# A change to a kernel

A Trainium2 kernel in raw Bass. Each change is traced through the code before it is run; then its result is given, and at the end why.

## The inputs

From the reference program:

~~~python
kernel_name = 'mk_early_fusion_embed_d1_tok_img1024_r4_210c10'
~~~

The reference program's inputs, by name, type and shape:

~~~text
x: float32 [16, 1, 256, 256]
x_txt: int32 [16, 77]
L0_txt_weight: float32 [50257, 256]
L0_attn_Wq: float32 [256, 256]
L0_attn_bq: float32 [256]
L0_attn_Wk: float32 [256, 256]
L0_attn_bk: float32 [256]
L0_attn_Wv: float32 [256, 256]
L0_attn_bv: float32 [256]
L0_attn_Wo: float32 [256, 256]
L0_attn_bo: float32 [256]
L0_attn_pos_bias: float32 [16, 128, 128]
L0_ffn_gate_w: float32 [8, 256]
L0_ffn_w1: float32 [8, 256, 512]
L0_ffn_w2: float32 [8, 512, 256]
L0_ffn_w3: float32 [8, 256, 512]
~~~

## The kernel

This version passes the check below. Parts that the changes do not touch are left out, as marked.

~~~python
from contextlib import ExitStack
import concourse.bass as bass
from concourse import mybir
F32 = mybir.dt.float32
BF16 = mybir.dt.bfloat16
I32 = mybir.dt.int32
U32 = mybir.dt.uint32
ALU = mybir.AluOpType
ACT = mybir.ActivationFunctionType
AX = mybir.AxisListType
P = 128
B, IMG, D = 16, 256, 256
TXT = 77
S = IMG + TXT
H, HD = 16, 16
WIN, STRIDE = 128, 64
STARTS = [i * STRIDE for i in range((S - WIN) // STRIDE + 1)] + [S - WIN]
NW = len(STARTS)
GH = 4
NG = H // GH
G = NW * NG
C = D // P
TILES = [(0, P), (P, P), (2 * P, TXT)]
NT = len(TILES)
Q_SLOTS = (0, 1, 2, 0, 1, 0)
K_SLOTS = (0, 0, 0, 1, 1, 2)
KROWS = HD * len(Q_SLOTS)
VW = 48
VCOLS = H // 2 * VW
SCALE = float(HD) ** -0.5
EPS = 1e-5
E, K, HID = 8, 2, 512
HC = HID // P
TOKENS = B * S
REGION = TOKENS + P
ROW = D + 2
MT = TOKENS * K // P + E
RING = 4
BIG = 3.0e38
def group_heads(g):
    return [8 * (g // 2) + g % 2 + 2 * i for i in range(GH)]
def build(nc, x, x_txt, table, Wq, bq, Wk, bk, Wv, bv, Wo, bo, pos_bias, gate_wT, w1, w2, w3, use, out):
    ctx = ExitStack()
    with ctx:
        def sb(name, shape, dt=F32):
            return ctx.enter_context(nc.sbuf_tensor(name, shape, dt))
        def pb(name, shape):
            return ctx.enter_context(nc.psum_tensor(name, shape, F32))
        def sem(name):
            return ctx.enter_context(nc.semaphore(name))
        slots_dram = nc.dram_tensor("expert_slots", [E * REGION + P, ROW], F32, kind="Internal").ap()
        parts_dram = nc.dram_tensor("qk_parts", [2, D, 3, S], BF16, kind="Internal").ap()
        LOADS = 16 * 12
        STACK_IN = 16 * 2 * len(Q_SLOTS)
# ... lines 55 to 75 left out
        before = sb("before", [P, P], BF16)
# ... lines 77 to 83 left out
        x_here = sb("x_here", [P, 2, IMG + 1])
        x_below = sb("x_below", [P, 2, IMG + 1])
        diag = sb("diag", [P, 2, IMG])
        anti = sb("anti", [P, 2, IMG])
# ... lines 88 to 96 left out
        xT = sb("xT", [P, C, S])
        qk = sb("qk", [P, 2 * C, S])
        rest = sb("rest", [P, C, S])
        parts = sb("parts", [P, 2 * C, 3, S], BF16)
# ... lines 101 to 108 left out
        ctxT = sb("ctxT", [P, C, S])
# ... lines 110 to 113 left out
        x2T = rest
# ... lines 115 to 155 left out
        m_bank = pb("m_bank", [P, 2, 512])
# ... lines 157 to 164 left out
        x_in = sem("x_in")
        idx_in = sem("idx_in")
        text_in = sem("text_in")
        diffs_ready = sem("diffs_ready")
        conv_step = sem("conv_step")
        image_ready = sem("image_ready")
# ... lines 171 to 177 left out
        xT_done = sem("xT_done")
        xT_ready = sem("xT_ready")
        qk_done = sem("qk_done")
        qk_ready = sem("qk_ready")
        part1_ready = sem("part1_ready")
        rest_ready = sem("rest_ready")
        part2_ready = sem("part2_ready")
        part3_ready = sem("part3_ready")
        parts_out = sem("parts_out")
        stack_in = sem("stack_in")
        v_done = sem("v_done")
        v_ready = sem("v_ready")
# ... lines 190 to 202 left out
        ctx_zero = sem("ctx_zero")
        ctx_added = sem("ctx_added")
        wo_done = sem("wo_done")
# ... lines 206 to 210 left out
        x2T_done = sem("x2T_done")
        x2T_ready = sem("x2T_ready")
        gate_done = sem("gate_done")
        gate_ready = sem("gate_ready")
        logits_done = sem("logits_done")
# ... lines 216 to 246 left out
        PEEL_END = B + 1
        def wait_apart(eng, semaphore, value):
            eng.wait_ge(semaphore, value)
            if not isinstance(value, int):
                eng.sem_inc(passed, 1)
        def run_steps(eng, step):
            for b in (-2, -1, 0):
                step(b, b % 2)
            with eng.Fori(0, 6) as i:
                step(i * 2 + 1, 1)
                step(i * 2 + 2, 0)
            for b in range(13, PEEL_END):
                step(b, b % 2)
        def run_tiles(eng, step):
            for t in range(RING):
                step(t, t)
            with eng.Fori(1, MT // RING) as i:
                for r in range(RING):
                    step(i * RING + r, r)
            for t in range(MT // RING * RING, MT):
                step(t, t % RING)
        def later(t, n):
            return not isinstance(t, int) or t >= n
        def has(b):
            if not isinstance(b, int):
                return True, True, True, True
            return 0 <= b < B, 1 <= b <= B, 0 <= b + 1 < B, 0 <= b + 2 < B
        @block.sync
        def _(sp):
            def load_weights():
                for dst, src in ((wq_sb, Wq), (wk_sb, Wk), (wv_sb, Wv), (wo_sb, Wo)):
                    sp.dma_start(dst[:, :, :], src.rearrange("(c p) n -> p c n", p=P)).then_inc(weights_in, 16)
                sp.dma_start(gate_sb[:, :, :], gate_wT.rearrange("(c p) n -> p c n", p=P)).then_inc(weights_in, 16)
                for dst, src in ((bq_col, bq), (bk_col, bk)):
                    for c in range(C):
                        sp.dma_start(dst[:, c:c + 1], src[c * P:(c + 1) * P].rearrange("(p a) -> p a", a=1))\
                                .then_inc(weights_in, 16)
                sp.dma_start(bv_row[:, :], bv.partition_broadcast(P)).then_inc(weights_in, 16)
                sp.dma_start(bo_row[:, :], bo.partition_broadcast(P)).then_inc(weights_in, 16)
                sp.dma_start(inv_use[:, :], use).then_inc(weights_in, 16)
# ... lines 287 to 306 left out
                def store_h2():
                    b0, hr = b - 1, h_res[1 - par]
                    wait_apart(sp, h2_ready, b0 * 2 + 2)
                    if isinstance(b, int):
                        dst = out[b0 * S:(b0 + 1) * S, :]
                    else:
                        dst = out[bass.ds(b0 * S, S), :]
                    sp.dma_start(dst[0:IMG, :].rearrange("(j p) n -> p j n", p=P), hr[:, 0:2, :]).then_inc(h2_stored, 16)
                    sp.dma_start(dst[IMG:S, :], hr[0:TXT, 2, :]).then_inc(h2_stored, 16)
# ... lines 316 to 357 left out
            def load_tile(t, r):
                row = sp.value_load(row_tab[0:1, bass.ds(t, 1)], min_val=0, max_val=E * REGION)
                if later(t, RING):
                    wait_apart(sp, y_added, (t - RING) * 16 + 16)
                sp.dma_start(g_rows[r], slots_dram[bass.ds(row, P), :]).then_inc(slot_in[r], 16)
# ... lines 363 to 365 left out
        def _(pool):
# ... lines 367 to 392 left out
            NEWTON = 3
            ROOT = 2 + 4 * NEWTON
            def inverse_root(moments, rstd, chain, b, done):
                first = b * (ROOT - 1)
                pool.tensor_scalar(var_eps[:, :], moments[:, :, 1], EPS, None, ALU.add).then_inc(chain, 1)
                wait_apart(pool, chain, first + 1)
                pool.tensor_scalar(rstd[:, :].bitcast(I32), var_eps[:, :].bitcast(I32), -0.5, float(0x5F3759DF),
                                   ALU.mult, ALU.add).then_inc(chain, 1)
                for i in range(NEWTON):
                    pool.wait_ge(chain, first + 2 + 4 * i)
                    pool.tensor_tensor(root_tmp[:, :], rstd[:, :], rstd[:, :], ALU.mult).then_inc(chain, 1)
                    pool.wait_ge(chain, first + 3 + 4 * i)
                    pool.tensor_tensor(root_tmp[:, :], root_tmp[:, :], var_eps[:, :], ALU.mult).then_inc(chain, 1)
                    wait_apart(pool, chain, first + 4 + 4 * i)
                    pool.tensor_scalar(root_tmp[:, :], root_tmp[:, :], -0.5, 1.5, ALU.mult, ALU.add).then_inc(chain, 1)
                    pool.wait_ge(chain, first + 5 + 4 * i)
                    ins = pool.tensor_tensor(rstd[:, :], rstd[:, :], root_tmp[:, :], ALU.mult)
                    ins.then_inc(chain if i < NEWTON - 1 else done, 1)
            def step(b, par):
                att, tail, proj, inp = has(b)
                known = isinstance(b, int)
                for k in range(G):
                    if inp and k == 2:
                        b2 = b + 2
                        pool.wait_ge(x_in, b2 * 64 + 64)
                        if not known or b2 >= 1:
                            pool.wait_ge(image_ready, b2)
                        pool.tensor_tensor(diag[:, :, :], x_here[:, :, 0:IMG], x_below[:, :, 1:IMG + 1],
                                           ALU.subtract).then_inc(diffs_ready, 1)
                        pool.tensor_tensor(anti[:, :, :], x_below[:, :, 0:IMG], x_here[:, :, 1:IMG + 1],
                                           ALU.subtract).then_inc(diffs_ready, 1)
                    if proj and k in (6, 10):
                        n, b1 = (0, b + 1) if k == 6 else (1, b + 1)
                        pool.wait_ge(part2_ready, b1 * 2 + n + 1)
                        pool.tensor_tensor(parts[:, 2 * n:2 * n + 2, 2, :], rest[:, :, :],
                                           parts[:, 2 * n:2 * n + 2, 1, :], ALU.subtract).then_inc(part3_ready, 1)
                    if proj and k in (3, 6):
                        n, b1 = (0, b + 1) if k == 3 else (1, b + 1)
                        pool.wait_ge(part1_ready, b1 * 2 + n + 1)
                        if n == 1 or not known or b1 >= 1:
                            pool.wait_ge(part3_ready, b1 * 2 + n)
                        if n == 0 and (not known or b1 >= 3):
                            pool.wait_ge(gate_done, b1 - 2)
                        pool.tensor_tensor(rest[:, :, :], qk[:, 2 * n:2 * n + 2, :], parts[:, 2 * n:2 * n + 2, 0, :],
                                           ALU.subtract).then_inc(rest_ready, 1)
                    v = (k - 5) // NG
                    if (k - 5) % NG == 3 and ((att and v >= 0) or (tail and v < 0)):
                        wv = b * NW + v
                        w = v % NW
                        pool.wait_ge(head_ready, wv + 1)
                        pool.wait_ge(ctx_zero, b + 1 if v >= 0 else b)
                        if w > 0:
                            pool.wait_ge(ctx_added, wv)
                        view = ctxT[:, :, STARTS[w]:STARTS[w] + WIN]
                        pool.tensor_tensor(view, view, head_out[:, (par + v) % 2, :].rearrange("p (c q) -> p c q", c=C),
                                           ALU.add).then_inc(ctx_added, 1)
                    if att and k == 7:
                        if not known or b >= 1:
                            wait_apart(pool, wo_done, b * 2)
                        pool.memset(ctxT[:, :, :], 0.0).then_inc(ctx_zero, 1)
                    if proj and k == 12:
                        b1 = b + 1
                        if known and b1 == 0:
                            pool.wait_ge(weights_in, LOADS)
                        pool.wait_ge(image_ready, b1 + 1)
                        pool.wait_ge(text_in, b1 * 16 + 16)
                        if not known or b1 >= 2:
                            pool.wait_ge(h2_stored, (b1 - 1) * 32)
                            pool.wait_ge(rows0_ready, (b1 - 1) * 3)
                        pool.tensor_tensor(h_res[1 - par][:, :, :], h_in[:, :, :],
                                           bo_row[:, :].unsqueeze(1).to_broadcast([P, NT, D]), ALU.add)\
                            .then_inc(res_ready, 1)
                    if inp and k == 12:
                        b2 = b + 2
                        pool.wait_ge(idx_in, b2 * 16 + 16)
                        if not known or b2 >= 1:
                            pool.wait_ge(res_ready, b2)
                            wait_apart(pool, xn_ready, b2 * 3)
                        pool.indirect_dma_start(h_in[0:TXT, 2, :], None, table,
                                                bass.IndirectOffsetOnAxis(text_idx[0:TXT, 0:1], 0)).then_inc(text_in, 16)
                    if inp and k == 16:
                        if not known or b + 2 >= 1:
                            pool.wait_ge(xn_ready, b * 3 + 6)
                        wait_apart(pool, ln1_step, b * 6 + 18)
                        inverse_root(moments1, rstd1, root1_step, b + 2, rstd1_ready)
                    if tail and k == 9:
                        if not known or b >= 2:
                            pool.wait_ge(rows0_ready, b * 3 - 3)
                        wait_apart(pool, ln2_step, b * 6)
                        inverse_root(moments2, rstd2, root2_step, b - 1, rstd2_ready)
                    if tail and k == 13:
                        b0 = b - 1
                        pool.wait_ge(rows0_ready, b0 * 3 + 3)
                        if not known or b0 >= 1:
# ... lines 487 to 500 left out
            def add_tile(t, r):
                pool.wait_ge(y_ready, t + 1)
                if later(t, 1):
                    wait_apart(pool, y_added, t * 16)
                pool.indirect_dma_start(out[:, :],
                                        bass.IndirectOffsetOnAxis(g_rows[r][:, D + 1:D + 2].bitcast(I32), 0),
                                        y_sb[r], None, compute_op=ALU.add).then_inc(y_added, 16)
# ... lines 508 to 511 left out
        def _(act):
            act.wait_ge(prep_done, 1)
            def step(b, par):
                att, tail, proj, inp = has(b)
                known = isinstance(b, int)
                for k in range(G):
# ... lines 518 to 541 left out
                    if (k - 4) % NG == 3 and ((att and v >= 0) or (tail and v < 0)):
                        act.wait_ge(weightT_done, b * NW + v + 1)
                        if not known or b * NW + v >= 1:
                            act.wait_ge(head_ready, b * NW + v)
                        act.activation(weightT[:, :], o_bank[:, (par + v) % 2, C * WIN:2 * C * WIN], ACT.Copy)\
                            .then_inc(weightT_ready, 1)
                    if proj and k in (2, 4):
                        b1, n = b + 1, k // 2 - 1
                        for c in range(C):
                            act.wait_ge(qk_done, b1 * 4 + 2 * n + c + 1)
                            if not known or b1 >= 1:
                                act.wait_ge(rest_ready, b1 * 2)
                            act.activation(qk[:, 2 * n + c, :], m_bank[:, c, 0:S], ACT.Identity,
                                           bias=(bq_col if n == 0 else bk_col)[:, c:c + 1],
                                           scale=(-SCALE if n == 0 else 1.0)).then_inc(qk_ready, 1)
                    if tail and k == 14:
                        act.wait_ge(gate_done, b)
                        if proj:
                            act.wait_ge(v_done, b * 2 + 4)
                        act.activation(gateT, m_bank[0:E, 0, 0:S], ACT.Copy).then_inc(gate_ready, 1)
                    if tail and k == 17:
                        act.wait_ge(below_ready, b)
                        if not known or b >= 2:
                            act.wait_ge(payload_ready, (b - 1) * 4)
                        act.activation(score_e[:, :, :], below_best[:, :, :], ACT.Exp).then_inc(score_e_ready, 1)
            run_steps(act, step)
            def gxT_tile(t, par):
                act.wait_ge(gxT_done, t + 1)
                if later(t, 2):
                    act.wait_ge(up_done, t - 1)
                act.activation(gxT[par], m_bank[:, 0, 0:D], ACT.Copy).then_inc(gxT_ready, 1)
            def tile_step(t, r):
                act.wait_ge(w1_done, t + 1)
                if later(t, 2):
                    act.wait_ge(hidT_done, t - 1)
                act.activation(hid[r % 2], s_bank[:, r % 2, :], ACT.Silu).then_inc(silu_ready, 1)
                if not isinstance(t, int) or t + 1 < MT:
                    gxT_tile(t + 1, 1 - r % 2)
# ... lines 580 to 582 left out
        def _(dve):
# ... lines 584 to 594 left out
            def moments_of(src, stats, moments, b, chain):
                for j in range(NT):
                    dve.bn_stats(stats[:, j, :], src[:, j, :]).then_inc(chain, 1)
                for j in range(NT):
                    wait_apart(dve, chain, b * 6 + 1 + j)
                    dve.bn_aggr(moments[:, j, :], stats[:, j, :]).then_inc(chain, 1)
            def normalise(src, moments, rstd, dst, done):
                for j in range(NT):
                    dve.tensor_scalar(dst(j), src[:, j, :], moments[:, j, 0:1], rstd[:, j:j + 1],
                                      ALU.subtract, ALU.mult).then_inc(done, 1)
            RS = 8
            PS = 3
            def step(b, par):
# ... lines 608 to 616 left out
                for k in range(G):
# ... lines 618 to 643 left out
                    if (k - 5) % NG == 3 and ((att and v >= 0) or (tail and v < 0)):
                        wv, vp = b * NW + v, (par + v) % 2
                        dve.wait_ge(weightT_ready, wv + 1)
                        if not known or wv >= 2:
                            dve.wait_ge(ctx_added, wv - 1)
                        dve.tensor_tensor(head_out[:, vp, :], o_bank[:, vp, 0:C * WIN], weightT[:, :], ALU.mult)\
                            .then_inc(head_ready, 1)
                    if proj and k == 0:
                        b1 = b + 1
                        dve.wait_ge(xT_done, b1 + 1)
                        if not known or b1 >= 1:
                            dve.wait_ge(v_done, b1 * 2)
                        if not known or b1 >= 3:
                            dve.wait_ge(logits_done, b1 - 2)
                        dve.tensor_copy(xT[:, :, :], m_bank[:, :, 0:S]).then_inc(xT_ready, 1)
                    if tail and k == 12:
                        dve.wait_ge(x2T_done, b)
                        if proj:
                            dve.wait_ge(part3_ready, b * 2 + 4)
                        dve.tensor_copy(x2T[:, :, :], m_bank[:, :, 0:S]).then_inc(x2T_ready, 1)
                    if proj and k in (3, 5):
                        n, b1 = (k - 3) // 2, b + 1
                        dve.wait_ge(qk_ready, b1 * 4 + 2 * n + 2)
                        if not known or b1 >= 1:
                            dve.wait_ge(parts_out, b1 * 32)
                        dve.tensor_copy(parts[:, 2 * n:2 * n + 2, 0, :], qk[:, 2 * n:2 * n + 2, :])\
                            .then_inc(part1_ready, 1)
                    if proj and k in (6, 10):
                        n, b1 = (0, b + 1) if k == 6 else (1, b + 1)
                        dve.wait_ge(rest_ready, b1 * 2 + n + 1)
                        dve.tensor_copy(parts[:, 2 * n:2 * n + 2, 1, :], rest[:, :, :]).then_inc(part2_ready, 1)
                    if proj and k == 6:
                        b1, vt = b + 1, v_win[1 - par]
                        if not known or b1 >= 2:
                            dve.wait_ge(pv_done, (b1 - 1) * G)
                        for n, w in enumerate((0, 2, 4)):
                            dve.wait_ge(v_done, b1 * 2 + 1 + n // 2)
                            cols = vt[:, w, :].rearrange("p (t a e) -> p t a e", a=3, e=HD)[:, :, 0:3:2, :]
                            src = m_bank[:, n // 2, (n % 2) * D:(n % 2) * D + D]
                            dve.tensor_tensor(cols, src.rearrange("p (t a e) -> p t a e", a=2, e=HD),
                                              bv_row[:, :].rearrange("p (t a e) -> p t a e", a=2, e=HD),
                                              ALU.add).then_inc(v_ready, 1)
                    if tail and k == 7:
                        b0, hr = b - 1, h_res[1 - par]
                        dve.wait_ge(wo_done, b0 * 2 + 1)
                        dve.wait_ge(res_ready, b0 + 1)
                        dve.tensor_tensor(hr[:, 0:2, :], m_bank[:, 0, :].rearrange("p (j n) -> p j n", j=2),
                                          hr[:, 0:2, :], ALU.add).then_inc(h2_ready, 1)
                        dve.wait_ge(wo_done, b0 * 2 + 2)
                        dve.tensor_tensor(hr[0:TXT, 2, :], m_bank[0:TXT, 1, 0:D], hr[0:TXT, 2, :], ALU.add)\
                            .then_inc(h2_ready, 1)
                    if tail and k == 8:
                        b0, hr = b - 1, h_res[1 - par]
                        dve.wait_ge(h2_ready, b0 * 2 + 2)
                        if not known or b0 >= 1:
                            dve.wait_ge(rows0_ready, b0 * 3)
                            dve.wait_ge(rstd2_ready, b0)
                        moments_of(hr, stats2, moments2, b0, ln2_step)
                    if tail and k == 11:
                        b0, hr = b - 1, h_res[1 - par]
                        dve.wait_ge(rstd2_ready, b0 + 1)
                        if not known or b0 >= 1:
                            dve.wait_ge(scattered, b0 * 96)
                            dve.wait_ge(x2T_done, b0)
                        normalise(hr, moments2, rstd2, lambda j: rows[:, 0, j, 0:D], rows0_ready)
                    if tail and k == 16:
                        b0 = b - 1
                        dve.wait_ge(logits_done, b0 + 1)
                        dve.tensor_copy(logits[:, :, :], m_bank[:, 1, 0:NT * E].rearrange("p (j e) -> p j e", j=NT))\
                            .then_inc(route_step, 1)
# ... lines 714 to 770 left out
                    if inp and k == 4:
                        b2 = b + 2
                        for n, d in enumerate((diag, anti)):
                            bits = d[:, :, :].bitcast(I32)
                            dve.wait_ge(diffs_ready, b2 * 2 + n + 1)
                            dve.tensor_scalar(bits, bits, 0x7FFFFFFF, None, ALU.bitwise_and).then_inc(conv_step, 1)
                    if inp and k == 12:
                        b2 = b + 2
                        dve.wait_ge(conv_step, b2 * 3 + 2)
                        dve.tensor_tensor(diag[:, :, :], diag[:, :, :], anti[:, :, :], ALU.add).then_inc(conv_step, 1)
                    if inp and k == 14:
                        b2 = b + 2
                        dve.wait_ge(conv_step, b2 * 3 + 3)
                        if not known or b2 >= 1:
                            dve.wait_ge(res_ready, b2)
                            dve.wait_ge(xn_ready, b2 * 3)
                        dve.tensor_scalar(h_in[:, 0:2, :], diag[:, :, :], 1.0, 0.0, ALU.min, ALU.max)\
                            .then_inc(image_ready, 1)
                    if inp and k == 15:
                        b2 = b + 2
                        dve.wait_ge(image_ready, b2 + 1)
                        dve.wait_ge(text_in, b2 * 16 + 16)
                        if not known or b2 >= 1:
                            dve.wait_ge(rstd1_ready, b2)
                        moments_of(h_in, stats1, moments1, b2, ln1_step)
                    if inp and k == 18:
                        b2 = b + 2
                        dve.wait_ge(rstd1_ready, b2 + 1)
                        if not known or b2 >= 1:
                            dve.wait_ge(xT_done, b2)
                        normalise(h_in, moments1, rstd1, lambda j: xn[:, j, :], xn_ready)
            run_steps(dve, step)
            steps = [0]
            def link(ins):
                steps[0] += 1
                ins.then_inc(table_step, 1)
                dve.wait_ge(table_step, steps[0])
# ... lines 808 to 833 left out
            def y_tile(t, r):
                dve.wait_ge(y_done, t + 1)
                if later(t, RING):
                    dve.wait_ge(y_added, (t - RING) * 16 + 16)
                dve.wait_ge(slot_in[r], (t - r) * (16 // RING) + 16)
                dve.tensor_scalar(y_sb[r], o_bank[:, 1, 0:D], g_rows[r][:, D:D + 1], None, ALU.mult)\
                    .then_inc(y_ready, 1)
            def tile_step(t, r):
                dve.wait_ge(silu_ready, t + 1)
                dve.wait_ge(up_done, t + 1)
                dve.tensor_tensor(hid[r % 2], hid[r % 2], t_bank[:, r % 2, :], ALU.mult).then_inc(hid_ready, 1)
                if later(t, 1):
                    y_tile(t - 1, (r - 1) % RING)
                dve.wait_ge(hidT_done, t + 1)
                if later(t, 2):
                    dve.wait_ge(y_done, t - 1)
                dve.tensor_copy(hidT[r % 2], o_bank[:, 0, :]).then_inc(hidT_ready, 1)
# ... lines 851 to 854 left out
        def _(pe):
# ... lines 856 to 858 left out
            def step(b, par):
                att, tail, proj, inp = has(b)
                known = isinstance(b, int)
                for k in range(G):
# ... lines 863 to 914 left out
                    if proj and k == 1:
# ... lines 916 to 919 left out
                        for c in range(C):
                            for j, (t0, n) in enumerate(TILES):
                                mm = pe.transpose(m_bank[:, c, t0:t0 + n], xn[0:n, j, c * P:(c + 1) * P], ident[0:n, 0:n])
                        mm.then_inc(xT_done, 1)
                    if proj and k in (2, 4):
                        n = k // 2 - 1
                        wt = wq_sb if n == 0 else wk_sb
                        for c in range(C):
                            if n == 0:
                                pe.wait_ge(xT_ready, b1 + 1)
                            else:
                                pe.wait_ge(qk_ready, b1 * 4 + c + 1)
                            for a in range(C):
                                mm = pe.matmul(m_bank[:, c, 0:S], wt[:, a, c * P:(c + 1) * P], xT[:, a, :],
                                               start=(a == 0), stop=(a == C - 1))
                            mm.then_inc(qk_done, 1)
                    if proj and k == 6:
                        for bank, o, w in ((0, 0, 0), (0, D, 2), (1, 0, 4)):
                            pe.wait_ge(qk_ready, b1 * 4 + 3 + bank)
                            for a in range(C):
                                mm = pe.matmul(m_bank[:, bank, o:o + D], xT[:, a, STARTS[w]:STARTS[w] + WIN],
                                               wv_sb[:, a, :], start=(a == 0), stop=(a == C - 1))
                            if w:
                                mm.then_inc(v_done, 1)
                    b0 = b - 1
                    if tail and k == 8:
                        pe.wait_ge(ctx_added, b0 * NW + NW)
                        if proj:
                            pe.wait_ge(v_ready, b1 * 3 + 3)
                        elif b0 >= 1:
                            pe.wait_ge(prefix_read, b0 * 4)
                            pe.wait_ge(route_step, b0 * 8)
                        for j, (t0, n) in enumerate(TILES):
                            for a in range(C):
                                mm = pe.matmul(m_bank[0:n, j // 2, (j % 2) * D:(j % 2) * D + D], ctxT[:, a, t0:t0 + n],
                                               wo_sb[:, a, :], start=(a == 0), stop=(a == C - 1))
                            if j:
                                mm.then_inc(wo_done, 1)
                    if tail and k == 12:
                        pe.wait_ge(rows0_ready, b0 * 3 + 3)
                        pe.wait_ge(h2_ready, b0 * 2 + 2)
                        for c in range(C):
                            for j, (t0, n) in enumerate(TILES):
                                mm = pe.transpose(m_bank[:, c, t0:t0 + n], rows[0:n, 0, j, c * P:(c + 1) * P],
                                                  ident[0:n, 0:n])
                        mm.then_inc(x2T_done, 1)
                    if tail and k == 14:
                        pe.wait_ge(x2T_ready, b0 + 1)
                        for a in range(C):
                            mm = pe.matmul(m_bank[0:E, 0, 0:S], gate_sb[:, a, :], x2T[:, a, :],
                                           start=(a == 0), stop=(a == C - 1))
                        mm.then_inc(gate_done, 1)
                    if tail and k == 16:
                        wait_apart(pe, gate_ready, b0 + 1)
                        for j, (t0, n) in enumerate(TILES):
                            mm = pe.transpose(m_bank[0:n, 1, j * E:(j + 1) * E], gateT[:, t0:t0 + n], ident[0:E, 0:E])
                        mm.then_inc(logits_done, 1)
                    if tail and k == 19:
                        pe.wait_ge(taken_ready, b0 + 1)
# ... lines 979 to 988 left out
            def gx_tile(t, r):
                pe.wait_ge(slot_in[r], (t - r) * (16 // RING) + 16)
                if later(t, 1):
                    pe.wait_ge(gxT_ready, t)
                for c in range(C):
                    mm = pe.transpose(m_bank[:, 0, c * P:(c + 1) * P], g_rows[r][:, c * P:(c + 1) * P], ident[:, :])
                mm.then_inc(gxT_done, 1)
            def up_tile(t, par):
                e = pe.value_load(exp_tab[0:1, bass.ds(t, 1)], min_val=0, max_val=E - 1)
                pe.wait_ge(gxT_ready, t + 1)
                if later(t, 2):
                    pe.wait_ge(hid_ready, t - 1)
                for bank, wt, done in ((s_bank, w1_sb, w1_done), (t_bank, w3_sb, up_done)):
                    for a in range(C):
                        mm = pe.matmul(bank[:, par, :], gxT[par][:, a * P:(a + 1) * P],
                                       wt[:, bass.ds(e, 1), a, :].rearrange("p o n -> p (o n)"),
                                       start=(a == 0), stop=(a == C - 1))
                    mm.then_inc(done, 1)
# ... lines 1007 to 1030 left out
_INS = ["x", "x_txt", "L0_txt_weight", "L0_attn_Wq", "L0_attn_bq", "L0_attn_Wk", "L0_attn_bk", "L0_attn_Wv",
        "L0_attn_bv", "L0_attn_Wo", "L0_attn_bo", "L0_attn_pos_bias", "L0_ffn_gate_w", "L0_ffn_w1", "L0_ffn_w2",
        "L0_ffn_w3"]
def kernel(**inputs):
# ... lines 1035 to 1040 left out
    for name in _INS:
# ... lines 1042 to 1048 left out
        args.append(nc.dram_tensor(f"in_{name}_dram", a.shape, _mybir.dt.from_np(a.dtype), kind="ExternalInput").ap())
# ... lines 1050 to 1054 left out
    args.append(nc.dram_tensor("counts_dram", counts.shape, _mybir.dt.from_np(counts.dtype), kind="ExternalInput").ap())
    args.append(nc.dram_tensor("out_dram", (TOKENS + P, D), _mybir.dt.float32, kind="ExternalOutput").ap())
# ... lines 1057 to 1060 left out
~~~

## The check

Each version is built for the chip and then run in the instruction-level simulator with its race detector on. The run must end, and the outputs must be finite and agree with the reference within bounds. A version can fail by a data race, a semaphore race, a deadlock, NaN or inf, wrong values, a read of memory that it has not written, or a refusal by the build. The simulator fills memory that was never written with NaN and refuses most reads of bytes that still belong to an earlier tile. The race detector takes semaphore waits and drains, with what follows from them, as order. Queue order serves between TensorE's matmuls and transposes, except in the row-tile case below; on another engine it does not order a compute instruction's write after an earlier compute instruction's read, whatever the distance. It also counts as data races, when nothing orders them, two engines on one PSUM bank and 32-partition quadrant, reads included; two matmuls from different row tiles of one tiling mode into one bank and quadrant; and two Pool instructions in which different Q7 cores both read or both write the same 16 partitions, the cores being counted from each operand's start partition. A wait on an engine's compute instruction covers its earlier compute instructions. Most reads of SBUF or PSUM bytes last written under another tensor's name are refused, padding included.

## Change 1, to the kernel above

~~~diff
--- before.py
+++ after.py
@@ -412,29 +412,6 @@
                 att, tail, proj, inp = has(b)
                 known = isinstance(b, int)
                 for k in range(G):
-                    if inp and k == 2:
-                        b2 = b + 2
-                        pool.wait_ge(x_in, b2 * 64 + 64)
-                        if not known or b2 >= 1:
-                            pool.wait_ge(image_ready, b2)
-                        pool.tensor_tensor(diag[:, :, :], x_here[:, :, 0:IMG], x_below[:, :, 1:IMG + 1],
-                                           ALU.subtract).then_inc(diffs_ready, 1)
-                        pool.tensor_tensor(anti[:, :, :], x_below[:, :, 0:IMG], x_here[:, :, 1:IMG + 1],
-                                           ALU.subtract).then_inc(diffs_ready, 1)
-                    if proj and k in (6, 10):
-                        n, b1 = (0, b + 1) if k == 6 else (1, b + 1)
-                        pool.wait_ge(part2_ready, b1 * 2 + n + 1)
-                        pool.tensor_tensor(parts[:, 2 * n:2 * n + 2, 2, :], rest[:, :, :],
-                                           parts[:, 2 * n:2 * n + 2, 1, :], ALU.subtract).then_inc(part3_ready, 1)
-                    if proj and k in (3, 6):
-                        n, b1 = (0, b + 1) if k == 3 else (1, b + 1)
-                        pool.wait_ge(part1_ready, b1 * 2 + n + 1)
-                        if n == 1 or not known or b1 >= 1:
-                            pool.wait_ge(part3_ready, b1 * 2 + n)
-                        if n == 0 and (not known or b1 >= 3):
-                            pool.wait_ge(gate_done, b1 - 2)
-                        pool.tensor_tensor(rest[:, :, :], qk[:, 2 * n:2 * n + 2, :], parts[:, 2 * n:2 * n + 2, 0, :],
-                                           ALU.subtract).then_inc(rest_ready, 1)
                     v = (k - 5) // NG
                     if (k - 5) % NG == 3 and ((att and v >= 0) or (tail and v < 0)):
                         wv = b * NW + v
@@ -446,11 +423,34 @@
                         view = ctxT[:, :, STARTS[w]:STARTS[w] + WIN]
                         pool.tensor_tensor(view, view, head_out[:, (par + v) % 2, :].rearrange("p (c q) -> p c q", c=C),
                                            ALU.add).then_inc(ctx_added, 1)
-                    if att and k == 7:
+                    if inp and k == 2:
+                        b2 = b + 2
+                        pool.wait_ge(x_in, b2 * 64 + 64)
+                        if not known or b2 >= 1:
+                            pool.wait_ge(image_ready, b2)
+                        pool.tensor_tensor(diag[:, :, :], x_here[:, :, 0:IMG], x_below[:, :, 1:IMG + 1],
+                                           ALU.subtract).then_inc(diffs_ready, 1)
+                        pool.tensor_tensor(anti[:, :, :], x_below[:, :, 0:IMG], x_here[:, :, 1:IMG + 1],
+                                           ALU.subtract).then_inc(diffs_ready, 1)
+                    if proj and k in (6, 9):
+                        n, b1 = (0, b + 1) if k == 6 else (1, b + 1)
+                        pool.wait_ge(part2_ready, b1 * 2 + n + 1)
+                        pool.tensor_tensor(parts[:, 2 * n:2 * n + 2, 2, :], rest[:, :, :],
+                                           parts[:, 2 * n:2 * n + 2, 1, :], ALU.subtract).then_inc(part3_ready, 1)
+                    if proj and k in (4, 7):
+                        n, b1 = (0, b + 1) if k == 4 else (1, b + 1)
+                        pool.wait_ge(part1_ready, b1 * 2 + n + 1)
+                        if n == 1 or not known or b1 >= 1:
+                            pool.wait_ge(part3_ready, b1 * 2 + n)
+                        if n == 0 and (not known or b1 >= 3):
+                            pool.wait_ge(gate_done, b1 - 2)
+                        pool.tensor_tensor(rest[:, :, :], qk[:, 2 * n:2 * n + 2, :], parts[:, 2 * n:2 * n + 2, 0, :],
+                                           ALU.subtract).then_inc(rest_ready, 1)
+                    if att and k == 8:
                         if not known or b >= 1:
                             wait_apart(pool, wo_done, b * 2)
                         pool.memset(ctxT[:, :, :], 0.0).then_inc(ctx_zero, 1)
-                    if proj and k == 12:
+                    if proj and k == 13:
                         b1 = b + 1
                         if known and b1 == 0:
                             pool.wait_ge(weights_in, LOADS)
@@ -462,7 +462,7 @@
                         pool.tensor_tensor(h_res[1 - par][:, :, :], h_in[:, :, :],
                                            bo_row[:, :].unsqueeze(1).to_broadcast([P, NT, D]), ALU.add)\
                             .then_inc(res_ready, 1)
-                    if inp and k == 12:
+                    if inp and k == 13:
                         b2 = b + 2
                         pool.wait_ge(idx_in, b2 * 16 + 16)
                         if not known or b2 >= 1:
@@ -470,17 +470,17 @@
                             wait_apart(pool, xn_ready, b2 * 3)
                         pool.indirect_dma_start(h_in[0:TXT, 2, :], None, table,
                                                 bass.IndirectOffsetOnAxis(text_idx[0:TXT, 0:1], 0)).then_inc(text_in, 16)
-                    if inp and k == 16:
+                    if inp and k == 17:
                         if not known or b + 2 >= 1:
                             pool.wait_ge(xn_ready, b * 3 + 6)
                         wait_apart(pool, ln1_step, b * 6 + 18)
                         inverse_root(moments1, rstd1, root1_step, b + 2, rstd1_ready)
-                    if tail and k == 9:
+                    if tail and k == 10:
                         if not known or b >= 2:
                             pool.wait_ge(rows0_ready, b * 3 - 3)
                         wait_apart(pool, ln2_step, b * 6)
                         inverse_root(moments2, rstd2, root2_step, b - 1, rstd2_ready)
-                    if tail and k == 13:
+                    if tail and k == 14:
                         b0 = b - 1
                         pool.wait_ge(rows0_ready, b0 * 3 + 3)
                         if not known or b0 >= 1:
@@ -545,16 +545,29 @@
                             act.wait_ge(head_ready, b * NW + v)
                         act.activation(weightT[:, :], o_bank[:, (par + v) % 2, C * WIN:2 * C * WIN], ACT.Copy)\
                             .then_inc(weightT_ready, 1)
-                    if proj and k in (2, 4):
+                    if proj and k == 0:
+                        b1 = b + 1
+                        act.wait_ge(xT_done, b1 + 1)
+                        if not known or b1 >= 1:
+                            act.wait_ge(v_done, b1 * 2)
+                        if not known or b1 >= 3:
+                            act.wait_ge(logits_done, b1 - 2)
+                        act.activation(xT[:, :, :], m_bank[:, :, 0:S], ACT.Copy).then_inc(xT_ready, 1)
+                    if proj and k in (2, 3, 4, 5):
                         b1, n = b + 1, k // 2 - 1
-                        for c in range(C):
+                        for c in (k % 2,):
                             act.wait_ge(qk_done, b1 * 4 + 2 * n + c + 1)
                             if not known or b1 >= 1:
                                 act.wait_ge(rest_ready, b1 * 2)
                             act.activation(qk[:, 2 * n + c, :], m_bank[:, c, 0:S], ACT.Identity,
                                            bias=(bq_col if n == 0 else bk_col)[:, c:c + 1],
                                            scale=(-SCALE if n == 0 else 1.0)).then_inc(qk_ready, 1)
-                    if tail and k == 14:
+                    if tail and k == 13:
+                        act.wait_ge(x2T_done, b)
+                        if proj:
+                            act.wait_ge(part3_ready, b * 2 + 4)
+                        act.activation(x2T[:, :, :], m_bank[:, :, 0:S], ACT.Copy).then_inc(x2T_ready, 1)
+                    if tail and k == 15:
                         act.wait_ge(gate_done, b)
                         if proj:
                             act.wait_ge(v_done, b * 2 + 4)
@@ -648,42 +661,29 @@
                             dve.wait_ge(ctx_added, wv - 1)
                         dve.tensor_tensor(head_out[:, vp, :], o_bank[:, vp, 0:C * WIN], weightT[:, :], ALU.mult)\
                             .then_inc(head_ready, 1)
-                    if proj and k == 0:
-                        b1 = b + 1
-                        dve.wait_ge(xT_done, b1 + 1)
-                        if not known or b1 >= 1:
-                            dve.wait_ge(v_done, b1 * 2)
-                        if not known or b1 >= 3:
-                            dve.wait_ge(logits_done, b1 - 2)
-                        dve.tensor_copy(xT[:, :, :], m_bank[:, :, 0:S]).then_inc(xT_ready, 1)
-                    if tail and k == 12:
-                        dve.wait_ge(x2T_done, b)
-                        if proj:
-                            dve.wait_ge(part3_ready, b * 2 + 4)
-                        dve.tensor_copy(x2T[:, :, :], m_bank[:, :, 0:S]).then_inc(x2T_ready, 1)
-                    if proj and k in (3, 5):
-                        n, b1 = (k - 3) // 2, b + 1
+                    if proj and k in (4, 6):
+                        n, b1 = k // 2 - 2, b + 1
                         dve.wait_ge(qk_ready, b1 * 4 + 2 * n + 2)
                         if not known or b1 >= 1:
                             dve.wait_ge(parts_out, b1 * 32)
                         dve.tensor_copy(parts[:, 2 * n:2 * n + 2, 0, :], qk[:, 2 * n:2 * n + 2, :])\
                             .then_inc(part1_ready, 1)
-                    if proj and k in (6, 10):
-                        n, b1 = (0, b + 1) if k == 6 else (1, b + 1)
+                    if proj and k in (5, 8):
+                        n, b1 = (0, b + 1) if k == 5 else (1, b + 1)
                         dve.wait_ge(rest_ready, b1 * 2 + n + 1)
                         dve.tensor_copy(parts[:, 2 * n:2 * n + 2, 1, :], rest[:, :, :]).then_inc(part2_ready, 1)
-                    if proj and k == 6:
+                    if proj and k in (6, 7):
                         b1, vt = b + 1, v_win[1 - par]
-                        if not known or b1 >= 2:
+                        if k == 6 and (not known or b1 >= 2):
                             dve.wait_ge(pv_done, (b1 - 1) * G)
-                        for n, w in enumerate((0, 2, 4)):
+                        for n, w in ((0, 0), (1, 2)) if k == 6 else ((2, 4),):
                             dve.wait_ge(v_done, b1 * 2 + 1 + n // 2)
                             cols = vt[:, w, :].rearrange("p (t a e) -> p t a e", a=3, e=HD)[:, :, 0:3:2, :]
                             src = m_bank[:, n // 2, (n % 2) * D:(n % 2) * D + D]
                             dve.tensor_tensor(cols, src.rearrange("p (t a e) -> p t a e", a=2, e=HD),
                                               bv_row[:, :].rearrange("p (t a e) -> p t a e", a=2, e=HD),
                                               ALU.add).then_inc(v_ready, 1)
-                    if tail and k == 7:
+                    if tail and k == 8:
                         b0, hr = b - 1, h_res[1 - par]
                         dve.wait_ge(wo_done, b0 * 2 + 1)
                         dve.wait_ge(res_ready, b0 + 1)
@@ -692,21 +692,21 @@
                         dve.wait_ge(wo_done, b0 * 2 + 2)
                         dve.tensor_tensor(hr[0:TXT, 2, :], m_bank[0:TXT, 1, 0:D], hr[0:TXT, 2, :], ALU.add)\
                             .then_inc(h2_ready, 1)
-                    if tail and k == 8:
+                    if tail and k == 9:
                         b0, hr = b - 1, h_res[1 - par]
                         dve.wait_ge(h2_ready, b0 * 2 + 2)
                         if not known or b0 >= 1:
                             dve.wait_ge(rows0_ready, b0 * 3)
                             dve.wait_ge(rstd2_ready, b0)
                         moments_of(hr, stats2, moments2, b0, ln2_step)
-                    if tail and k == 11:
+                    if tail and k == 12:
                         b0, hr = b - 1, h_res[1 - par]
                         dve.wait_ge(rstd2_ready, b0 + 1)
                         if not known or b0 >= 1:
                             dve.wait_ge(scattered, b0 * 96)
                             dve.wait_ge(x2T_done, b0)
                         normalise(hr, moments2, rstd2, lambda j: rows[:, 0, j, 0:D], rows0_ready)
-                    if tail and k == 16:
+                    if tail and k == 17:
                         b0 = b - 1
                         dve.wait_ge(logits_done, b0 + 1)
                         dve.tensor_copy(logits[:, :, :], m_bank[:, 1, 0:NT * E].rearrange("p (j e) -> p j e", j=NT))\
@@ -774,11 +774,11 @@
                             bits = d[:, :, :].bitcast(I32)
                             dve.wait_ge(diffs_ready, b2 * 2 + n + 1)
                             dve.tensor_scalar(bits, bits, 0x7FFFFFFF, None, ALU.bitwise_and).then_inc(conv_step, 1)
-                    if inp and k == 12:
+                    if inp and k == 11:
                         b2 = b + 2
                         dve.wait_ge(conv_step, b2 * 3 + 2)
                         dve.tensor_tensor(diag[:, :, :], diag[:, :, :], anti[:, :, :], ALU.add).then_inc(conv_step, 1)
-                    if inp and k == 14:
+                    if inp and k == 15:
                         b2 = b + 2
                         dve.wait_ge(conv_step, b2 * 3 + 3)
                         if not known or b2 >= 1:
@@ -786,14 +786,14 @@
                             dve.wait_ge(xn_ready, b2 * 3)
                         dve.tensor_scalar(h_in[:, 0:2, :], diag[:, :, :], 1.0, 0.0, ALU.min, ALU.max)\
                             .then_inc(image_ready, 1)
-                    if inp and k == 15:
+                    if inp and k == 16:
                         b2 = b + 2
                         dve.wait_ge(image_ready, b2 + 1)
                         dve.wait_ge(text_in, b2 * 16 + 16)
                         if not known or b2 >= 1:
                             dve.wait_ge(rstd1_ready, b2)
                         moments_of(h_in, stats1, moments1, b2, ln1_step)
-                    if inp and k == 18:
+                    if inp and k == 19:
                         b2 = b + 2
                         dve.wait_ge(rstd1_ready, b2 + 1)
                         if not known or b2 >= 1:
@@ -921,10 +921,10 @@
                             for j, (t0, n) in enumerate(TILES):
                                 mm = pe.transpose(m_bank[:, c, t0:t0 + n], xn[0:n, j, c * P:(c + 1) * P], ident[0:n, 0:n])
                         mm.then_inc(xT_done, 1)
-                    if proj and k in (2, 4):
+                    if proj and k in (2, 3, 4, 5):
                         n = k // 2 - 1
                         wt = wq_sb if n == 0 else wk_sb
-                        for c in range(C):
+                        for c in (k % 2,):
                             if n == 0:
                                 pe.wait_ge(xT_ready, b1 + 1)
                             else:
@@ -933,8 +933,8 @@
                                 mm = pe.matmul(m_bank[:, c, 0:S], wt[:, a, c * P:(c + 1) * P], xT[:, a, :],
                                                start=(a == 0), stop=(a == C - 1))
                             mm.then_inc(qk_done, 1)
-                    if proj and k == 6:
-                        for bank, o, w in ((0, 0, 0), (0, D, 2), (1, 0, 4)):
+                    if proj and k in (6, 7):
+                        for bank, o, w in ((0, 0, 0), (0, D, 2)) if k == 6 else ((1, 0, 4),):
                             pe.wait_ge(qk_ready, b1 * 4 + 3 + bank)
                             for a in range(C):
                                 mm = pe.matmul(m_bank[:, bank, o:o + D], xT[:, a, STARTS[w]:STARTS[w] + WIN],
@@ -942,20 +942,21 @@
                             if w:
                                 mm.then_inc(v_done, 1)
                     b0 = b - 1
-                    if tail and k == 8:
-                        pe.wait_ge(ctx_added, b0 * NW + NW)
+                    if tail and k in (8, 9):
+                        pe.wait_ge(ctx_added, b0 * NW + (2 if k == 8 else NW))
                         if proj:
-                            pe.wait_ge(v_ready, b1 * 3 + 3)
-                        elif b0 >= 1:
+                            pe.wait_ge(v_ready, b1 * 3 + (2 if k == 8 else 3))
+                        elif b0 >= 1 and k == 8:
                             pe.wait_ge(prefix_read, b0 * 4)
                             pe.wait_ge(route_step, b0 * 8)
-                        for j, (t0, n) in enumerate(TILES):
+                        for j in (0,) if k == 8 else (1, 2):
+                            t0, n = TILES[j]
                             for a in range(C):
                                 mm = pe.matmul(m_bank[0:n, j // 2, (j % 2) * D:(j % 2) * D + D], ctxT[:, a, t0:t0 + n],
                                                wo_sb[:, a, :], start=(a == 0), stop=(a == C - 1))
                             if j:
                                 mm.then_inc(wo_done, 1)
-                    if tail and k == 12:
+                    if tail and k == 13:
                         pe.wait_ge(rows0_ready, b0 * 3 + 3)
                         pe.wait_ge(h2_ready, b0 * 2 + 2)
                         for c in range(C):
@@ -963,13 +964,13 @@
                                 mm = pe.transpose(m_bank[:, c, t0:t0 + n], rows[0:n, 0, j, c * P:(c + 1) * P],
                                                   ident[0:n, 0:n])
                         mm.then_inc(x2T_done, 1)
-                    if tail and k == 14:
+                    if tail and k == 15:
                         pe.wait_ge(x2T_ready, b0 + 1)
                         for a in range(C):
                             mm = pe.matmul(m_bank[0:E, 0, 0:S], gate_sb[:, a, :], x2T[:, a, :],
                                            start=(a == 0), stop=(a == C - 1))
                         mm.then_inc(gate_done, 1)
-                    if tail and k == 16:
+                    if tail and k == 17:
                         wait_apart(pe, gate_ready, b0 + 1)
                         for j, (t0, n) in enumerate(TILES):
                             mm = pe.transpose(m_bank[0:n, 1, j * E:(j + 1) * E], gateT[:, t0:t0 + n], ident[0:E, 0:E])
~~~

### Trace

1. Hunks, in order.
 - Pool, first hunk: the `diag`/`anti` block, the `parts[..., 2, :]` block and the `rest` block move below the `ctxT` add. Their slots become k=2, k in (6, 9) and k in (4, 7). The `ctxT` memset goes from k=7 to k=8.
 - Pool, rest: `h_res` and the gather go from 12 to 13, `rstd1` from 16 to 17, `rstd2` from 9 to 10, and the later tail block from 13 to 14.
 - ACT: takes over the `xT` copy (k=0) and the `x2T` copy (k=13). The `qk` evacuation is spread over k=2..5, and `gateT` goes to 15.
 - DVE: loses the `xT` and `x2T` copies. Parts copies are at 4, 6 and 5, 8, V is at 6, 7, and tail and input blocks are shifted.
 - PE: QK at 2..5, V at 6, 7, Wo at 8, 9, `x2T` transposes at 13, gate at 15, logits at 17. All use `m_bank`.

2. Constants. S = 256+77 = 333. (333-128)//64+1 = 4 starts, plus 205, gives `STARTS` = 0, 64, 128, 192, 205 and NW=5. NG = 16//4 = 4, so G=20. The `ctxT` add and `head_out` blocks run where (k-5)%4 == 3: k = 0, 4, 8, 12, 16 with v = -2, -1, 0, 1, 2. `has(b)` gives att for b in 0..15, tail for 1..16, proj for -1..14, inp for -2..13.

3. PE and ACT splitting of Q and K. k=2: n=0, c=0. k=3: n=0, c=1. k=4: n=1, c=0. k=5: n=1, c=1. `qk_done` thresholds `b1 * 4 + 2 * n + c + 1` run 1, 2, 3, 4 for b1=0, and PE increments in that order. K into bank 0 waits `qk_ready` 1, into bank 1 waits 2, so each bank is evacuated first. The counts agree.

4. `xT` on ACT. Who reads bank contents, and does PE overwrite them too early? `act.activation(xT[:, :, :], m_bank[:, :, 0:S], ACT.Copy)` increments `xT_ready`, and the first Q matmul has `pe.wait_ge(xT_ready, b1 + 1)`. The waits on `xT_done`, `v_done` and `logits_done` moved with the copy. ScalarE may read PSUM and write SBUF by the Trainium skill's PSUM page, so the operand is legal. For b1=0 only `xT_done` >= 1 is required. ACT waits at its k=0 for PE's k=1; part of PE's k=0 and k=1, and ACT's earlier lines in the slot, are left out, so a cross-engine loop there cannot be settled.

5. The Pool/DVE chain for `rest`, at step b=-1 (b1=0). DVE k=4 makes part1 for n=0; Pool k=4 waits `part1_ready` 1 and writes `rest`; DVE k=5 waits `rest_ready` 1 and gives `part2_ready` 1; Pool k=6 gives `part3_ready` 1. DVE k=6 copies n=1 after `qk_ready` 4; Pool k=7 waits `part1_ready` 2 and `part3_ready` 1; DVE k=8 waits `rest_ready` 2; Pool k=9 waits `part2_ready` 2. Each producer stands before its consumer in queue order, so this chain closes.

6. `x2T` aliases `rest`. ACT's write at k=13 has `act.wait_ge(part3_ready, b * 2 + 4)`: at b=1 that is 6, which covers b1=0..2. At b=15 proj is false, but ACT at b=14 already waited for 32, the last value. The next `rest` write waits `gate_done`. Ordered.

7. V and Wo. V at k=6 fills bank 0, increments once (w=2), and k=7 fills bank 1. DVE's third V add is at k=7 with `v_done` `b1*2+2`. Wo j=0 at k=8 waits `v_ready` `b1*3+2`, after both bank 0 adds, and `ctx_added` `b0*5+2`; its tokens 0..127 are touched only by windows 0 and 64, the third window starting at 128. j=1 and j=2 wait for all five windows and `v_ready` `b1*3+3`. Without proj at b=15 and 16, the k=8 waits on `prefix_read` and `route_step` precede k=9 on the same PE queue. That split holds.

8. Pool's order inside slot k=8. The printed order after the change is the `ctxT` add, then `diag`, then part3, then `rest`, then `if att and k == 8:` with the memset. The add at k=8 has (8-5)%4 = 3 and v=0, so it runs for att. It contains `pool.wait_ge(ctx_zero, b + 1 if v >= 0 else b)`. Does any earlier instruction supply that count? `ctx_zero` is incremented by `pool.memset(ctxT[:, :, :], 0.0).then_inc(ctx_zero, 1)`, once per att step. In the old code the memset sat at k=7, so it was queued one slot before the add at k=8. Now it is in the same slot, below the add.

9. Numbers for the first att step, b=0, par=0. Slots b=-2 and b=-1 have att false, so no memset ran and `ctx_zero` is 0. At b=0, k=0 and k=4 need tail, which is false. At k=8 Pool first waits `head_ready` >= 1, then `ctx_zero` >= 1. The only printed instruction that raises it to 1 is the memset further down the same Pool queue, which Pool cannot issue until the wait passes. A middle step has the same form: at b=7 it needs 8 while seven memsets have run.

10. Could a hidden increment rescue it? The uses `b + 1` for v >= 0 and `b` for v < 0 fit exactly one memset per batch. An extra earlier increment would let the old code's add at b start before its zeroing was counted. Pool lines before and after are partly left out, but the printed count leaves no room for one.

11. Consequences and remaining shifts. `ctx_added` stays at 0; PE's Wo at b=1 waits for it, and DVE's `head_out` waits `ctx_added` `wv - 1` from wv=2, so the other engines stop behind Pool. The input shifts are consistent: DVE k=15 image, Pool k=13 gather, DVE k=16 moments, Pool k=17 root, DVE k=19 normalise. The tail order 8, 9, 10, 12, 13, 15, 17 also follows its dependencies.

12. Weighing. The self-wait of Pool at b=0, k=8 is certain on every schedule, and no printed line before it shows a race or a wrong operand. The unresolved ACT slot-0 ordering would also be a hang if it failed. The forecast is a deadlock on `ctx_zero`.

Verdict before the run: it deadlocks (chance of passing: 2 in 100).

### Result

The version deadlocked.

~~~text
DeadlockException: Deadlock detected!
simulate(): machine quiescent with 16 timeline(s) still parked — deadlock:
  Core 0: PL waits for an instruction of its own.
  The program has branches, so an instruction said to be still to come may never run.
  Core 0: PL is stuck at I-900 (TensorTensor, kernel.py:424): ctx_zero (Sem146) is 0 and must be >= 1. PL I-901 (Memset, kernel.py:452) would add 1, but comes 1 instruction after this wait, on the same engine; 5 more instructions would add to it.
  Core 0: DVE is stuck at I-3523 (EventSemaphore, just before kernel.py:787): res_ready (Sem120) is 1 and must be >= 2. PL I-910 (TensorTensor, kernel.py:462) would add 1, but comes 6 instructions after I-900, where PL is stuck; 4 more instruct
~~~

## Trying a fix

Steps 8 and 9 found this fault: PL I-900 is the v=0 `ctxT` add, whose `ctx_zero` wait needs 1 from memset I-901 behind it on Pool. The line `if att and k == 8:` sets it off. DVE's missing `res_ready` count follows. A repair must queue the memset before that add, after the k=4 add.

~~~diff
--- before.py
+++ after.py
@@ -447,5 +447,5 @@
                         pool.tensor_tensor(rest[:, :, :], qk[:, 2 * n:2 * n + 2, :], parts[:, 2 * n:2 * n + 2, 0, :],
                                            ALU.subtract).then_inc(rest_ready, 1)
-                    if att and k == 8:
+                    if att and k == 7:
                         if not known or b >= 1:
                             wait_apart(pool, wo_done, b * 2)
~~~

The memset again stands between the adds of k=4 and k=8, so `ctx_zero` reaches `b + 1` first. Its `wo_done` wait now reaches to PE's k=9. That needs V from DVE's k=7 and the adds up to k=4, and Pool's k=7 `rest` precedes the memset, so no printed loop appears. The remaining risk is a left-out line in ACT's or PE's first slots, where `xT` moved, or another fault hidden by the early stop. Chance of passing: 82 in 100.

The patched version passed the check.

The run confirms that the cycle on `ctx_zero` is gone and that the moved `xT` copy and the other shifts close in the simulator; the patched version was not run on a chip. The patch cures the fault and adds no wait. It gives up one line of the change, the memset's shift to k=8. By the printed code another place would keep the shift: slot 8, ahead of the add.

## Why change 1 failed

A wait can be met by its own engine only if the increment stands before it in program order. In the passing kernel the memset ran one slot before the v=0 add, so its place further down the loop body did no harm.

A chip would be harmed too: the Trainium skill's debugging-hangs page lists an unsatisfiable set of semaphore waits as a cause of hangs, and its PSUM page calls the GpSimdE queue strict FIFO.

The trace in hindsight. The trace's forecast was right, by the right cause; steps 8 and 9 decided it, and they hold. Step 4 left open whether ACT's slot-0 `xT` copy makes a cross-engine loop, since lines around it are left out; the patched version leaves that copy alone and passes, so in the simulator it does not. Step 10 inferred from the thresholds, over left-out Pool lines, that no hidden increment exists; the message agrees, since it has the count still at 0 and places the memset behind the wait. Steps 5 to 7 and 11 found the other shifts consistent, and the patched version keeps them all.

To carry over. When blocks in a slot-scheduled loop change slot or place, check each pair on one engine whose order may have changed: slot first, then printed order within a slot. If a wait needs an increment from its own engine, that increment must be issued before the wait. A wait that needs only the counts of earlier steps may stand ahead of this step's increment.
